# Router numerators folded into the state projection matmul, with per-batch PSUM banks, a DRAM round trip for the router rows and a transpose back before routing

A Trainium2 kernel in raw Bass, reviewed for correctness before it was run.

## The reference

~~~python
import numpy as np
import jax
import jax.numpy as jnp
def _softmax(x, axis=-1):
    return jax.nn.softmax(x, axis=axis)
def _gelu(x):
    return jax.nn.gelu(x, approximate=True)
def _silu(x):
    return jax.nn.silu(x)
def _sigmoid(x):
    return jax.nn.sigmoid(x)
def _layernorm(x, axis=-1, eps=1e-05):
    m = jnp.mean(x, axis=axis, keepdims=True)
    v = jnp.var(x, axis=axis, keepdims=True)
    return (x - m) / jnp.sqrt(v + eps)
def _scatter_add(tgt, idx, src, axis=0):
    return tgt.at[idx].add(src)
def _segment_sum(src, seg, n):
    return jax.ops.segment_sum(src, seg, n)
kernel_name = 'mk_prb_d1_jaxref_r4_eb16c9'
def setup_inputs(seed: int=0):
    np.random.seed(seed)
    _w = jnp.asarray
    def _L0_attn_setup():
        import jax, jax.numpy as jnp
        import numpy as np
        D_MODEL = 256
        STATE_DIM = 64
        BATCH = 4
        SEQ_LEN = 1024
        key = jax.random.key(seed)
        k_u, k_B, k_C = jax.random.split(key, 3)
        u = jax.random.normal(k_u, (BATCH, SEQ_LEN, D_MODEL), dtype=jnp.float32)
        log_lambda = jnp.linspace(2.94, 4.6, STATE_DIM, dtype=jnp.float32)
        B_w = jax.random.normal(k_B, (STATE_DIM, D_MODEL), dtype=jnp.float32) / np.sqrt(D_MODEL)
        C_w = jax.random.normal(k_C, (D_MODEL, STATE_DIM), dtype=jnp.float32) / np.sqrt(STATE_DIM)
        D = jnp.ones((D_MODEL,), dtype=jnp.float32)
        return {'u': u, 'log_lambda': log_lambda, 'B_w': B_w, 'C_w': C_w, 'D': D}
    _L0_attn_in = _L0_attn_setup()
    def _L0_ffn_setup():
        import jax, jax.numpy as jnp
        import numpy as np
        B, S, D, E, F = (4, 512, 256, 8, 1024)
        MIN_CAPACITY = 4
        def _make_waff():
            g = D // E
            scale = E / D
            w = np.zeros((E, D), np.float32)
            for i in range(E):
                w[i, i * g:(i + 1) * g] = scale
            return jnp.asarray(w)
        key = jax.random.key(seed)
        ks = jax.random.split(key, 6)
        inputs = jax.random.normal(ks[0], (B, S, D), dtype=jnp.float32)
        W1 = jax.random.normal(ks[1], (E, D, F), dtype=jnp.float32) * (1.0 / np.sqrt(D))
        b1 = jnp.zeros((E, F), dtype=jnp.float32)
        W2 = jax.random.normal(ks[2], (E, F, D), dtype=jnp.float32) * (1.0 / np.sqrt(F))
        b2 = jnp.zeros((E, D), dtype=jnp.float32)
        return {'inputs': inputs, 'waff': _make_waff(), 'W1': W1, 'b1': b1, 'W2': W2, 'b2': b2, 'affinity_threshold': jnp.float32(0.5)}
    _L0_ffn_in = _L0_ffn_setup()
    _d = {'L0_attn_u': _L0_attn_in['u'], 'L0_attn_log_lambda': _L0_attn_in['log_lambda'], 'L0_attn_B_w': _L0_attn_in['B_w'], 'L0_attn_C_w': _L0_attn_in['C_w'], 'L0_attn_D': _L0_attn_in['D'], 'L0_ffn_waff': _L0_ffn_in['waff'], 'L0_ffn_W1': _L0_ffn_in['W1'], 'L0_ffn_b1': _L0_ffn_in['b1'], 'L0_ffn_W2': _L0_ffn_in['W2'], 'L0_ffn_b2': _L0_ffn_in['b2'], 'L0_ffn_affinity_threshold': _L0_ffn_in['affinity_threshold']}
    _x0 = _d['L0_attn_u']
    _d['L0_attn_u'] = jax.random.normal(jax.random.fold_in(jax.random.key(seed), 1), (16, 512, 256), dtype=_x0.dtype)
    del _x0
    return _d
def reference(L0_attn_u, L0_attn_log_lambda, L0_attn_B_w, L0_attn_C_w, L0_attn_D, L0_ffn_waff, L0_ffn_W1, L0_ffn_b1, L0_ffn_W2, L0_ffn_b2, L0_ffn_affinity_threshold):
    def _L0_attn_ref(u, log_lambda, B_w, C_w, D):
        import jax, jax.numpy as jnp
        import numpy as np
        D_MODEL = 256
        STATE_DIM = 64
        BATCH = 4
        SEQ_LEN = 1024
        batch, seq_len, d = u.shape
        Bu = jnp.einsum('bld,nd->bln', u, B_w)
        lam = jax.nn.sigmoid(log_lambda)
        t = jnp.arange(seq_len, dtype=lam.dtype)
        kernel = lam[None, :] ** t[:, None]
        fft_len = 1
        while fft_len < 2 * seq_len:
            fft_len *= 2
        K_hat = jnp.fft.rfft(kernel, n=fft_len, axis=0)
        Bu_hat = jnp.fft.rfft(Bu, n=fft_len, axis=1)
        h_hat = K_hat[None, :, :] * Bu_hat
        h = jnp.fft.irfft(h_hat, n=fft_len, axis=1)[:, :seq_len, :]
        y = jnp.einsum('bln,dn->bld', h, C_w) + D * u
        return y
    def _L0_ffn_ref(inputs, waff, W1, b1, W2, b2, affinity_threshold):
        import jax, jax.numpy as jnp
        import numpy as np
        B, S, D, E, F = (4, 512, 256, 8, 1024)
        MIN_CAPACITY = 4
        def _make_waff():
            g = D // E
            scale = E / D
            w = np.zeros((E, D), np.float32)
            for i in range(E):
                w[i, i * g:(i + 1) * g] = scale
            return jnp.asarray(w)
        num = jnp.einsum('bsd,ed->bse', inputs, waff)
        x_norm = jnp.linalg.norm(inputs, axis=-1, keepdims=True)
        w_norm = jnp.linalg.norm(waff, axis=-1)
        aff = num / (x_norm * w_norm[None, None, :] + 1e-09)
        router_probs = jax.nn.softmax(aff, axis=-1)
        cap = jnp.floor(S * jax.nn.sigmoid(aff.mean() - affinity_threshold)).astype(jnp.int32)
        cap = jnp.minimum(jnp.maximum(cap, MIN_CAPACITY), S)
        tcr = jax.nn.one_hot(jnp.argmax(router_probs, axis=-1), E, dtype=inputs.dtype)
        order = jnp.argsort(-aff, axis=1)
        ranks = jnp.argsort(order, axis=1)
        ecr = (ranks < cap).astype(inputs.dtype)
        dispatch = tcr * ecr
        masks = jnp.moveaxis(dispatch, -1, 0)
        def body(acc, expert):
            W1e, b1e, W2e, b2e, me = expert
            xi = inputs * me[..., None]
            h = jax.nn.gelu(xi @ W1e + b1e, approximate=False)
            return (acc + (h @ W2e + b2e), None)
        out, _ = jax.lax.scan(body, jnp.zeros_like(inputs), (W1, b1, W2, b2, masks))
        return out
    x = L0_attn_u
    xn = _layernorm(x, axis=-1)
    x = x + _L0_attn_ref(xn, L0_attn_log_lambda, L0_attn_B_w, L0_attn_C_w, L0_attn_D) + _L0_ffn_ref(xn, L0_ffn_waff, L0_ffn_W1, L0_ffn_b1, L0_ffn_W2, L0_ffn_b2, L0_ffn_affinity_threshold)
    return x
_drawn_inputs = setup_inputs
def setup_inputs(seed=0):
    import zlib
    import numpy as np
    out = dict(_drawn_inputs(seed))
    spreads = {'L0_attn_D': (1.0, 0.2), 'L0_ffn_b1': (0.0, 0.302), 'L0_ffn_b2': (0.0, 0.1)}
    factors = {}
    for name, (base, spread) in spreads.items():
        noise = np.random.default_rng([zlib.crc32(name.encode()), seed]).standard_normal(out[name].shape)
        drawn = base * np.exp(spread * noise) if base else spread * noise
        out[name] = jnp.asarray(drawn.astype(out[name].dtype))
    for name, factor in factors.items():
        out[name] = (out[name] * factor).astype(out[name].dtype)
    return out
~~~

## The kernel before

This version passed the check below.

Parts that the change does not touch are left out, as marked.

~~~python
import concourse.bass as bass
from concourse import mybir
from contextlib import ExitStack
F32 = mybir.dt.float32
F16 = mybir.dt.float16
I32 = mybir.dt.int32
ACT = mybir.ActivationFunctionType
ALU = mybir.AluOpType
AX = mybir.AxisListType
RMAX = bass.bass_isa.ReduceOp.max
P = 128
def moe_ssm_kernel(nc, u, log_lambda, B_w, C_w, D_w, waff, W1, b1, W2, b2, threshold, out, xn_dram, base_dram):
    B, S, D = u.shape
    N = B_w.shape[0]
    E, _, F = W1.shape
    Q = S // P
    T = B * Q
    TOKENS = B * S
    K = D // P
    C = F // P
    W = 2 * P
    NT = TOKENS // W + E - 1
    NS = 2 * NT
    PAIRS = B // 2
    UW = K * F
    assert N == 64 and B * E == P and K * F == C * D
    EPS = 1e-5
    XS = 2.0 ** 11
    NEAR = -(2.0 ** -25)
    u_q = u.rearrange("b (q p) d -> b p q d", p=P)
    xn_q = xn_dram.rearrange("(b q p) d -> b p q d", p=P, q=Q)
    base_q = base_dram.rearrange("(b q p) d -> b p q d", p=P, q=Q)
    out_rows = out.rearrange("b s d -> (b s) d")
    w1_v = W1.rearrange("e (k p) f -> e p k f", p=P)
    w2_v = W2.rearrange("e (c p) d -> e p c d", p=P)
    with ExitStack() as ctx:
        def sb(name, cols, dt=F32, rows=P):
            return ctx.enter_context(nc.sbuf_tensor(name, [rows, cols], dt))
        def sem(name):
            return ctx.enter_context(nc.semaphore(name))
        def part_(t, off, n):
            return t[:, off:off + n]
        whi = sb("whi", 2 * E * UW, F16)
        wlo = sb("wlo", 2 * E * UW, F16)
        ring = sb("ring", 4 * UW)
        work = sb("work", 10 * Q * D)
        ident = sb("ident", P)
        ones = sb("ones", P)
        iota_f = sb("iota_f", P)
        pcol = sb("pcol", 2)
        bt = sb("bt", K * N)
        wat = sb("wat", K * E)
        ct = sb("ct", D)
        d_bc = sb("d_bc", D)
        c_bc = sb("c_bc", D)
        b1t = sb("b1t", E * C)
        lam = sb("lam", 4)
        small = sb("small", 64)
        lam_c = lam[:, 3:4]
        newt = sb("newt", 2 * Q)
        stats = sb("stats", 2 * Q * 6)
        exp_w = sb("exp_w", 2 * E, I32)
        exp_h = sb("exp_h", E, I32)
        tmp_i = sb("tmp_i", 2 * E, I32)
# ... lines 65 to 80 left out
        mv = [part_(mv_s, n * 4 * Q, 4 * Q) for n in range(2)]
        rstd = [part_(rstd_s, n * 2 * Q, 2 * Q) for n in range(2)]
        ve = [part_(ve_s, n * 2 * Q, 2 * Q) for n in range(2)]
        def part(t, off, n):
            return t[:, off:off + n]
        QD = Q * D
        xb = [part(work, n * QD, QD).rearrange("p (q d) -> p q d", q=Q) for n in range(4)]
        xnb = [part(work, (4 + n) * QD, QD).rearrange("p (q d) -> p q d", q=Q) for n in range(2)]
        xnt = [part(work, (6 + n) * QD, QD).rearrange("p (k s) -> p k s", k=K) for n in range(2)]
        hs = [part(work, 8 * QD + n * S, S) for n in range(2)]
        dxn = part(work, 9 * QD, QD).rearrange("p (q d) -> p q d", q=Q)
        iota_i = part(work, 9 * QD + 3 * D, P).bitcast(I32)
        idx_all = part(work, 9 * QD + P, NS).bitcast(I32)
        mask_slot = part(work, 9 * QD + P + NS, NS)
        tile_expert = part(work, 9 * QD + P + 2 * NS, NT).bitcast(I32)
        gb16 = part(work, 9 * QD + P + 2 * NS + NT, E * C).bitcast(F16)
        ones16 = part(work, 9 * QD + 2 * D, P // 2).bitcast(F16)
        tri16 = part(work, 9 * QD + 2 * D + P // 2, P // 2).bitcast(F16)
        raw = [part(ring, n * UW, UW) for n in range(4)]
        st_b = dxn.rearrange("p q d -> p (q d)")[0:N, 0:D]
        st_c = hs[0][:, 0:K * 2 * N].rearrange("p (k r n) -> p k r n", k=K, r=2)
        st_w = hs[1][0:E, 0:D]
        st_b1 = dxn.rearrange("p q d -> p (q d)")[0:E * C, D:D + P]
        st_b2 = hs[1][0:E, D:2 * D]
        watsq = dxn.rearrange("p q d -> p (q d)")[:, 2 * D:2 * D + K * E]
        TE = T * E
        aff, a_rows, eq_rows = [part(work, n * TE, TE) for n in range(3)]
        oh16 = part(work, 3 * TE, TE // 2).bitcast(F16)
        o = 3 * TE + TE // 2
        (best, rowmax, pos, hi_f, lo_f, tnum, mtok, xnorm, sq0, sq1, ratio) = [part(work, o + n * T, T) for n in range(11)]
        pos_i, hi_i, lo_i = [part(work, o + (11 + n) * T, T).bitcast(I32) for n in range(3)]
        o += 14 * T
        lo16 = part(work, o, T * P // 2).bitcast(F16).rearrange("p (t l) -> p t l", l=P)
        e16 = part(work, o + T * P // 2, T * NS // 2).bitcast(F16).rearrange("p (t j) -> p t j", j=NS)
        diff, cnt_e, scan_e, pos4, den = [part(work, o + n * TE, TE) for n in range(5)]
        v16 = part(ring, 4 * UW - T * NS, T * NS).bitcast(F16).rearrange("p (r t j) -> p r t j", r=2, j=NS)
        g_bc = part(ring, 0, E * D)
        tcmp = part(ring, E * D, NT * E)
        gelu_b = part(ring, E * D + NT * E, E * C)
        HW = C * W
        h32 = part(ring, E * D, HW)
        hpar = [part(ring, E * D + HW, HW), part(ring, E * D + 2 * HW, HW)]
        hhi = [x[:, 0:HW // 2].bitcast(F16) for x in hpar]
        hlo = [x[:, HW // 2:HW].bitcast(F16) for x in hpar]
        xg, bg, og, yr = [[part(work, (2 * m + n) * 2 * D, 2 * D) for n in range(2)] for m in range(4)]
        xhi, xlo = [[part(work, 16 * D + (2 * m + n) * D, D).bitcast(F16).rearrange("p (k t) -> p k t", k=K)
                     for n in range(2)] for m in range(2)]
        def psum(name, cols):
            return ctx.enter_context(nc.psum_tensor(name, [P, cols], F32))
        ps_t = psum("ps_t", 1024)
        ps_bu = psum("ps_bu", 512)
        ps_num = psum("ps_num", 512)
        ps_y = psum("ps_y", 1024)
        ps_s = psum("ps_s", 512)
        ps_g = psum("ps_g", 512)
        def y_bank(h, q):
            if h == 0:
                return ps_y[:, q * D:(q + 1) * D]
            return (ps_s, ps_g)[q // 2][:, q % 2 * D:(q % 2 + 1) * D]
        ps_h = [ps_t[:, 0:512], ps_t[:, 512:1024], ps_y[:, 0:512], ps_y[:, 512:1024]]
        CQ = C // 4
        QW = CQ * W
        ps_x = [ps_s, ps_g]
        ps_o = [ps_bu, ps_num]
        s = {n: sem(n) for n in (
            "params_in", "consts", "pe_const", "dve_const", "act_const",
            "x_in0", "x_in1", "x_in2", "x_in3", "w_in0", "w_in1", "w_in2", "w_in3",
            "stats", "std", "rstd_ok", "xn_ok", "xt_ok", "xt_out", "num_ok", "bu_ok", "scan_ok", "y_ok",
            "dx_ok", "base_ok", "xn_out0", "xn_out1", "base_out0", "base_out1", "base_out2", "base_out3",
            "wsum_ok", "wmax_ok", "wscale_ok", "whi_ok", "wlo_ok",
            "dve_chain", "r_pe", "r_act", "r_dve", "r_pool", "g_pe", "g_dve",
            "oh_pos", "inv_pe", "idx_ok", "m_ok",
            "gx0", "gx1", "gb0", "gb1", "sc0", "sc1", "ix", "ib",
            "f_xt", "f_xhi", "f_xlo", "f_h", "f_gelu", "f_hhi", "f_hlo", "f_y", "f_yr", "f_ym", "f_o",
            "gates", "cleared", "r_dve2", "r_pool2", "newton", "wchain", "ratio_c")}
        block = ctx.enter_context(nc.Block())
        x_in = [s[f"x_in{n}"] for n in range(4)]
        w_in = [s[f"w_in{n}"] for n in range(4)]
        xn_out = [s[f"xn_out{n}"] for n in range(2)]
        base_out = [s[f"base_out{n}"] for n in range(4)]
        def wait(eng, sm, v):
            if not (isinstance(v, int) and v <= 0):
                eng.wait_ge(sm, v)
        PARAMS = 10 * 16
        PEEL = 4
        assert NT % 2 == 1
        @block.sync
        def _(sp):
            def load(dst, src):
                sp.dma_start(dst, src).then_inc(s["params_in"], 16)
            for n in range(2):
                sp.dma_start(xb[n], u_q[n]).then_inc(x_in[n], 16)
            load(st_b, B_w)
            load(st_c[:, :, 0, :], C_w.rearrange("(k p) n -> p k n", p=P))
            load(st_c[:, :, 1, :], C_w.rearrange("(k p) n -> p k n", p=P))
            load(st_w, waff)
            load(st_b1, b1.rearrange("e (c f) -> (e c) f", f=P))
            load(st_b2, b2)
            load(lam[0:N, 0:1], log_lambda)
            load(lam[N:2 * N, 0:1], log_lambda)
            load(d_bc[:, :], D_w.partition_broadcast(P))
            load(thr_bc[:, :], threshold.partition_broadcast(P))
            for n in range(2, 4):
                sp.dma_start(xb[n], u_q[n]).then_inc(x_in[n], 16)
            def number(v, top):
                return v if isinstance(v, int) else sp.snap(v, min_val=0, max_val=top)
            def rows_out(bat, n, pair):
                b = number(bat, B - 1)
                done = bat + 1 if isinstance(bat, int) else sp.snap(bat + 1)
                sp.wait_ge(s["xn_ok"], done)
                sp.dma_start(xn_q[bass.ds(b, 1)].rearrange("a p q d -> (a p) q d"), xnb[n % 2]).then_inc(xn_out[n % 2], 16)
            def base_rows_out(bat, n):
                b = number(bat, B - 1)
                done = bat + 1 if isinstance(bat, int) else sp.snap(bat + 1)
                sp.wait_ge(s["base_ok"], done)
                sp.dma_start(base_q[bass.ds(b, 1)].rearrange("a p q d -> (a p) q d"), xb[n]).then_inc(base_out[n], 16)
            def rows_in(bat, n, left):
                b = number(bat, B - 1)
                left = left if isinstance(left, int) else sp.snap(left)
                sp.wait_ge(base_out[n], left)
                sp.dma_start(xb[n], u_q[bass.ds(b, 1)].rearrange("a p q d -> (a p) q d")).then_inc(x_in[n], 16)
            def weights_in(e, w, cut_before):
                e_, n = number(e, E - 1), cut_before[1]
                done = cut_before[0] if isinstance(cut_before[0], int) else sp.snap(cut_before[0])
                sp.wait_ge(s["wlo_ok"], done)
                src = (w1_v if w == 0 else w2_v)[bass.ds(e_, 1)].rearrange("a p k f -> (a p) k f")
                sp.dma_start(raw[n].rearrange("p (k f) -> p k f", k=K if w == 0 else C), src).then_inc(w_in[n], 16)
            def turn(i, first=False, last=False):
                for pr in range(2):
                    for h in range(2):
                        rows_out(i * 4 + (2 * pr + h), 2 * pr + h, None)
                    m = 2 - 2 * pr
                    if not (first and pr == 0):
                        for h in range(2):
                            base_rows_out(i * 4 + (2 * pr - 2 + h), m + h)
                        if not (last and pr == 1):
                            for h in range(2):
                                rows_in(i * 4 + (2 * pr + 2 + h), m + h, i * 16 + 16 * pr)
                    if not last:
                        for w in range(2):
                            weights_in(i * 2 + (pr + 2), w, (i * 4 + (2 * pr + w + 1), 2 * pr + w))
            turn(0, first=True)
            with sp.Fori(1, PAIRS // 2 - 1) as i:
                turn(i)
            turn(PAIRS // 2 - 1, last=True)
            for h in range(2):
                base_rows_out(B - 2 + h, 2 + h)
        @block.gpsimd
        def _(pool):
            g = nc.gpsimd
            link_n = [0]
            def link(ins):
                link_n[0] += 1
                ins.then_inc(s["r_pool"], 1)
                pool.wait_ge(s["r_pool"], link_n[0])
            link(g.memset(ident[:], 1.0))
            link(g.affine_select(out=ident[:], in_=ident[:], compare_op=ALU.is_equal, fill=0.0, base=0,
                                 pattern=[[-1, P]], channel_multiplier=1))
            link(g.memset(ones[:], 1.0))
            link(g.iota(iota_i[:], [[1, P]], base=0, channel_multiplier=0))
            link(g.tensor_copy(iota_f[:], iota_i[:]))
            link(g.iota(iota_i[:, 0:1], [[0, 1]], base=1, channel_multiplier=1))
            g.tensor_copy(pcol[:, 0:1], iota_i[:, 0:1]).then_inc(s["consts"], 1)
            pool.wait_ge(s["consts"], 1)
            def gate(before):
                wait(pool, s["gates"], before)
                g.tensor_tensor(cnt[:, 5:6], ones[:, 0:1], ones[:, 0:1], ALU.add).then_inc(s["gates"], 1)
            def weight_bound(uu, n):
                pool.wait_ge(s["wsum_ok"], uu + 1)
                gate(uu)
                g.partition_all_reduce(wmax[:, n:n + 1], wsum[:, n:n + 1], P, RMAX).then_inc(s["wmax_ok"], 1)
            def turn(i, last=False):
                for pr in range(2):
                    for h in range(2):
                        n = 2 * pr + h
                        bat = i * 4 + n
                        pool.wait_ge(s["xn_ok"], bat + 1)
                        wait(pool, s["dx_ok"], bat * 2)
                        g.tensor_tensor(dxn, xnb[h], d_bc[:].rearrange("p (a d) -> p a d", a=1).to_broadcast([P, Q, D]),
                                        ALU.mult).then_inc(s["dx_ok"], 1)
# ... lines 261 to 281 left out
            g.affine_select(out=tri16, in_=ones16, compare_op=ALU.is_gt, fill=0.0, base=0,
                            pattern=[[1, P]], channel_multiplier=-1).then_inc(s["r_pool2"], 1)
            pool.wait_ge(s["r_dve"], 2)
            g.partition_all_reduce(small[:, 56:64], small[:, 48:56], P, RMAX).then_inc(s["r_pool2"], 1)
            pool.wait_ge(s["idx_ok"], 1)
            for p in range(2):
                g.memset(xg[p], 0.0)
                g.memset(bg[p], 0.0).then_inc(s["cleared"], 1)
            pool.wait_ge(s["cleared"], 2)
            bound = pool.to_reg(TOKENS - 1)
            def is_tile(j):
# ... lines 293 to 344 left out
        def _(act):
            a = nc.scalar
            def wload(e, w, slot):
                v = (w1_v if w == 0 else w2_v)[bass.ds(e, 1)].rearrange("a p k f -> (a p) k f")
                dst = raw[slot].rearrange("p (k f) -> p k f", k=K if w == 0 else C)
                act.dma_start(dst, v).then_inc(w_in[slot], 16)
            for n in range(4):
                wload(n // 2, n % 2, n)
            act.wait_ge(s["params_in"], PARAMS)
            a.activation(lam[:, 1:2], lam[:, 0:1], ACT.Exp, scale=-1.0).then_inc(s["act_const"], 1)
            act.wait_ge(s["pe_const"], 5)
            a.activation(small[:, 0:E], ps_g[:, 0:E], ACT.Sqrt).then_inc(s["act_const"], 1)
            def deviation(pair, pr):
                act.wait_ge(s["stats"], pair + 1)
                a.activation(rstd[pr], ve[pr], ACT.Sqrt).then_inc(s["std"], 1)
            def weight_sums(pair, pr, loads):
                for w in range(2):
                    n = 2 * pr + w
                    act.wait_ge(w_in[n], loads)
                    a.activation(whi[:, bass.ds((pair * 2 + w) * UW, UW)], raw[n], ACT.Abs,
                                 accum_out=wsum[:, n:n + 1]).then_inc(s["wsum_ok"], 1)
            def turn(i, first=False, last=False):
                for pr in range(2):
                    pair = i * 2 + pr
                    for h in range(2):
                        for k in range(K):
                            m = (2 * pr + h) * K + k
                            act.wait_ge(s["xt_ok"], i * (4 * K) + (m + 1))
                            if not (first and pr == 0):
                                act.wait_ge(s["bu_ok"], pair)
                            a.copy(xnt[h][:, k, :], ps_t[:, k * S:(k + 1) * S]).then_inc(s["xt_out"], 1)
                    for w in range(2):
                        n = 2 * pr + w
                        uu = i * 4 + n
                        act.wait_ge(s["wscale_ok"], uu + 1)
                        a.activation(whi[:, bass.ds(uu * UW, UW)], raw[n], ACT.Copy,
                                     scale=scale_w[:, bass.ds(uu, 1)]).then_inc(s["whi_ok"], 1)
                    if not (last and pr == 1):
                        weight_sums(pair + 1, 1 - pr, i * 16 + 16 * (1 + pr))
                        deviation(pair + 1, 1 - pr)
            deviation(0, 0)
            weight_sums(0, 0, 16)
            turn(0, first=True)
            with act.Fori(1, PAIRS // 2 - 1) as i:
                turn(i)
            turn(PAIRS // 2 - 1, last=True)
            act.wait_ge(s["r_dve"], 1)
            a.activation(sq0, xnorm, ACT.Sqrt).then_inc(s["r_act"], 1)
            act.wait_ge(s["wlo_ok"], 2 * E)
            a.activation(gelu_b, b1t[:, :], ACT.Gelu).then_inc(s["r_act"], 1)
            act.wait_ge(s["r_dve"], 4)
            a.activation(small[:, 20:21], small[:, 19:20], ACT.Exp, scale=-1.0).then_inc(s["r_act"], 1)
            def split_x(j, p):
                act.wait_ge(s["f_xt"], j + 1)
                if not (isinstance(j, int) and j < 2):
                    act.wait_ge(s["f_h"], (j - 1) * 4)
                a.activation(xhi[p].rearrange("p k t -> p (k t)"), ps_x[p][:, 0:K * W], ACT.Copy,
                             scale=XS).then_inc(s["f_xhi"], 1)
            def hidden(j):
                e = act.value_load(tile_expert[0:1, bass.ds(j, 1)], min_val=0, max_val=E - 1)
                for qt in range(4):
                    act.wait_ge(s["f_h"], j * 4 + (1 + qt))
                    if not (isinstance(j, int) and j < 1):
                        act.wait_ge(s["f_hlo"], (j - 1) * 4 + (1 + qt))
                    for c in range(qt * CQ, (qt + 1) * CQ):
                        ins = a.activation(h32[:, c * W:(c + 1) * W], ps_h[qt][:, c % CQ * W:(c % CQ + 1) * W], ACT.Gelu,
                                           bias=b1t[:, bass.ds(e * C + c, 1)], scale=inv_in[:, bass.ds(e, 1)])
                    ins.then_inc(s["f_gelu"], 1)
            act.wait_ge(s["idx_ok"], 1)
            def step(j, p):
                split_x(j + 1, 1 - p)
# ... lines 416 to 424 left out
        def _(pe):
# ... lines 426 to 433 left out
            for k in range(K):
                last = t.transpose(ps_s[:, 384 + k * E:384 + (k + 1) * E], st_w[:, k * P:(k + 1) * P], ident[0:E, 0:E])
            last.then_inc(s["pe_const"], 1)
            t.transpose(ps_g[:, 64:64 + E * C], st_b1, ident[0:E * C, 0:E * C]).then_inc(s["pe_const"], 1)
            t.matmul(ps_g[:, 128:128 + D], ones[0:E, :], st_b2, start=True, stop=True).then_inc(s["pe_const"], 1)
            pe.wait_ge(s["dve_const"], 1)
            for k in range(K):
                last = t.matmul(ps_g[:, 0:E], ones[:], watsq[:, k * E:(k + 1) * E], start=(k == 0), stop=(k == K - 1))
            last.then_inc(s["pe_const"], 1)
            def turn(i):
                for pr in range(2):
                    pair = i * 2 + pr
                    for h in range(2):
                        bat = i * 4 + (2 * pr + h)
                        pe.wait_ge(s["xn_ok"], bat + 1)
                        for k in range(K):
                            if not (isinstance(i, int) and i == 0 and pr == 0 and h == 0):
                                pe.wait_ge(s["xt_out"], bat * K + (k + 1 - K))
                            for q in range(Q):
                                last = t.transpose(ps_t[:, k * S + q * P:k * S + (q + 1) * P],
                                                   xnb[h][:, q, k * P:(k + 1) * P], ident[:])
                            last.then_inc(s["xt_ok"], 1)
                    for h in range(2):
                        bat = i * 4 + (2 * pr + h)
                        pe.wait_ge(s["xt_out"], bat * K + K)
                        for q in range(Q):
                            for k in range(K):
                                last = t.matmul(ps_num[:, bass.ds(bat * E + q * B * E, E)],
                                                xnt[h][:, k, q * P:(q + 1) * P], wat[:, k * E:(k + 1) * E],
                                                start=(k == 0), stop=(k == K - 1))
                        last.then_inc(s["num_ok"], 1)
                        if h == 0 and not (isinstance(i, int) and i == 0 and pr == 0):
                            pe.wait_ge(s["scan_ok"], pair)
                        for k in range(K):
                            last = t.matmul(ps_bu[h * N:(h + 1) * N, :], bt[:, k * N:(k + 1) * N], xnt[h][:, k, :],
                                            start=(k == 0), stop=(k == K - 1))
                    last.then_inc(s["bu_ok"], 1)
                    pe.wait_ge(s["scan_ok"], pair + 1)
                    for h in range(2):
                        bat = i * 4 + (2 * pr + h)
                        if not (isinstance(i, int) and i == 0 and pr == 0):
                            pe.wait_ge(s["base_ok"], bat - 1)
                        for q in range(Q):
                            last = t.matmul(y_bank(h, q), hs[pr][h * N:(h + 1) * N, q * P:(q + 1) * P],
                                            ct[h * N:(h + 1) * N, :], start=True, stop=True)
                        last.then_inc(s["y_ok"], 1)
            pe.wait_ge(s["dve_const"], 2)
            turn(0)
            with pe.Fori(1, PAIRS // 2) as i:
                turn(i)
            pe.wait_ge(s["oh_pos"], 1)
            pe.wait_ge(s["r_pool2"], 1)
            t.matmul(ps_s[:, 0:TE], tri16, oh16, start=True, stop=True)
            t.matmul(ps_bu[:, 0:TE], ones16, oh16, start=True, stop=True).then_inc(s["r_pe"], 1)
            pe.wait_ge(s["g_dve"], 1)
            for e in range(E):
                if e >= 2:
                    pe.wait_ge(s["g_dve"], e)
                dst = (ps_g, ps_num)[e % 2][:, 0:D]
                for c in range(C):
                    n = e * C + c
                    w2h = whi[:, (2 * e + 1) * UW + c * D:(2 * e + 1) * UW + (c + 1) * D]
                    w2l = wlo[:, (2 * e + 1) * UW + c * D:(2 * e + 1) * UW + (c + 1) * D]
                    gh = gb16[:, n:n + 1].to_broadcast([P, P])
                    gl = gb16[:, E * C + n:E * C + n + 1].to_broadcast([P, P])
                    t.matmul(dst, gh, w2h, start=(c == 0), stop=False)
                    t.matmul(dst, gh, w2l, start=False, stop=False)
# ... lines 501 to 503 left out
            for q in range(Q):
                last = t.transpose(ps_t[:, q * P:(q + 1) * P], aff[:, q * P:(q + 1) * P], ident[:])
            last.then_inc(s["r_pe"], 1)
            t.matmul(ps_y[:, 0:1], ones[:], small[:, 16:17], start=True, stop=True).then_inc(s["r_pe"], 1)
            pe.wait_ge(s["oh_pos"], 2)
            for tt in range(T):
# ... lines 510 to 579 left out
        def _(dve):
# ... lines 581 to 586 left out
            def power_of_two(dst, src, n, exps):
# ... lines 588 to 590 left out
                link(v.tensor_scalar(dst.bitcast(I32), exps, 23, None, ALU.logical_shift_left))
            def stats_of(pair, nb, first):
                pr = nb // 2
                for h in range(2):
# ... lines 595 to 597 left out
                    else:
                        dve.wait_ge(x_in[n], first)
                    for q in range(Q):
                        c = (h * Q + q) * 6
                        last = v.bn_stats(stats[:, c:c + 6], xb[n][:, q, :])
                last.then_inc(s["r_dve2"], 1)
                dve.wait_ge(s["r_dve2"], pair * 2 + 1)
                v.memset(cnt[:, 4:5], 0.0)
                for c in range(2 * Q):
                    last = v.bn_aggr(mv[pr][:, 2 * c:2 * c + 2], stats[:, c * 6:(c + 1) * 6])
                last.then_inc(s["r_dve2"], 1)
                dve.wait_ge(s["r_dve2"], pair * 2 + 2)
                v.tensor_scalar(ve[pr], mv[pr].rearrange("p (t m) -> p t m", m=2)[:, :, 1],
                                EPS, None, ALU.add).then_inc(s["stats"], 1)
            def rstd_of(pair, pr):
# ... lines 613 to 626 left out
                v.tensor_tensor(newt[:, :], mv[pr].rearrange("p (t m) -> p t m", m=2)[:, :, 1], r_,
                                ALU.mult).then_inc(s["ratio_c"], 1)
                dve.wait_ge(s["ratio_c"], pair + 1)
                v.tensor_tensor(ratio_all[:, bass.ds(pair * (2 * Q), 2 * Q)], newt[:, :], r_, ALU.mult)
            def weight_scales(pair, pr):
                for w in range(2):
# ... lines 633 to 643 left out
                    v.tensor_scalar(scale_w[:, bass.ds(uu, 1)].bitcast(I32), ex, 23, None,
                                    ALU.logical_shift_left).then_inc(s["wscale_ok"], 1)
            def add_y(bat, n):
                dve.wait_ge(s["y_ok"], bat + 1)
                dve.wait_ge(s["dx_ok"], bat * 2 + 2)
                xf = xb[n].rearrange("p q d -> p (q d)")
                if n % 2 == 0:
                    v.tensor_tensor(xf, ps_y[:, :], xf, ALU.add).then_inc(s["base_ok"], 1)
                else:
                    v.tensor_tensor(xf[:, 0:2 * D], ps_s[:, 0:2 * D], xf[:, 0:2 * D], ALU.add)
                    v.tensor_tensor(xf[:, 2 * D:4 * D], ps_g[:, 0:2 * D], xf[:, 2 * D:4 * D],
                                    ALU.add).then_inc(s["base_ok"], 1)
            def turn(i, first=False, last=False):
                for pr in range(2):
                    pair = i * 2 + pr
                    for h in range(2):
                        n = 2 * pr + h
                        bat = i * 4 + n
                        if not (first and pr == 0):
                            dve.wait_ge(s["xt_ok"], (bat - 1) * K)
                            dve.wait_ge(s["dx_ok"], (bat - 2) * 2 + 1)
                            dve.wait_ge(xn_out[h], pair * 16)
                        for q in range(Q):
                            tt = h * Q + q
                            ins = v.tensor_scalar(xnb[h][:, q, :], xb[n][:, q, :], mv[pr][:, 2 * tt:2 * tt + 1],
                                                  rstd[pr][:, tt:tt + 1], ALU.subtract, ALU.mult)
                        ins.then_inc(s["xn_ok"], 1)
                    if not (first and pr == 0):
                        for h in range(2):
                            add_y(i * 4 + (2 * pr - 2 + h), 2 - 2 * pr + h)
                    dve.wait_ge(s["bu_ok"], pair + 1)
                    v.tensor_tensor_scan(hs[pr], lam_c.to_broadcast([P, S]), ps_bu[:, :], 0.0, ALU.mult,
                                         ALU.add).then_inc(s["scan_ok"], 1)
                    for w in range(2):
                        n = 2 * pr + w
                        uu = i * 4 + n
                        dve.wait_ge(s["whi_ok"], uu + 1)
                        v.scalar_tensor_tensor(out=wlo[:, bass.ds(uu * UW, UW)], in0=raw[n],
                                               scalar=scale_w[:, bass.ds(uu, 1)], in1=whi[:, bass.ds(uu * UW, UW)],
                                               op0=ALU.mult, op1=ALU.subtract).then_inc(s["wlo_ok"], 1)
                    if not (last and pr == 1):
                        stats_of(pair + 1, 2 * (1 - pr), i * 16 + 16 * (1 + pr))
                        weight_scales(pair + 1, 1 - pr)
                        rstd_of(pair + 1, 1 - pr)
            stats_of(0, 0, None)
            dve.wait_ge(s["pe_const"], 2)
            v.tensor_copy(bt[:, :], ps_s[:, 0:K * N])
            v.tensor_copy(ct[:, :], ps_s[:, 128:128 + D])
            link(v.tensor_copy(wat[:, :], ps_s[:, 384:384 + K * E]))
            v.tensor_tensor(watsq, wat[:, :], wat[:, :], ALU.mult).then_inc(s["dve_const"], 1)
            dve.wait_ge(s["pe_const"], 5)
            dve.wait_ge(s["act_const"], 1)
            link(v.tensor_scalar(lam[:, 2:3], lam[:, 1:2], 1.0, None, ALU.add))
            link(v.reciprocal(lam[:, 3:4], lam[:, 2:3]))
            dve.wait_ge(s["act_const"], 2)
            v.tensor_copy(b1t[:, :], ps_g[:, 64:64 + E * C])
            v.tensor_copy(c_bc[:, :], ps_g[:, 128:128 + D])
            link(v.tensor_scalar(small[:, 8:16], small[:, 0:8], 1e-30, None, ALU.max))
            link(v.reciprocal(small[:, 24:32], small[:, 8:16]))
            link(v.tensor_tensor(small[:, 32:40], small[:, 24:32], ps_g[:, 0:E], ALU.mult))
            link(v.tensor_tensor(small[:, 8:16], small[:, 0:8], small[:, 32:40], ALU.add))
            link(v.tensor_scalar(wnorm[:, :], small[:, 8:16], 0.5, None, ALU.mult))
            v.memset(cnt[:, 0:1], 0.0).then_inc(s["dve_const"], 1)
            rstd_of(0, 0)
            weight_scales(0, 0)
            turn(0, first=True)
            with dve.Fori(1, PAIRS // 2 - 1) as i:
                turn(i)
            turn(PAIRS // 2 - 1, last=True)
            for h in range(2):
                add_y(B - 2 + h, 2 + h)
            for n in range(4):
                dve.wait_ge(base_out[n], 16 * (B // 4))
            for n in range(2):
                dve.wait_ge(xn_out[n], 16 * (B // 2))
            dve.wait_ge(s["num_ok"], B)
            def te(x):
                return x.rearrange("p (t e) -> p t e", e=E)
            def bt_(x):
                return x.rearrange("p (t a) -> p t a", a=1).to_broadcast([P, T, E])
            def be_(x):
                return x.rearrange("p (a e) -> p a e", a=1).to_broadcast([P, T, E])
            link(v.tensor_copy(xnorm.rearrange("p (q b) -> p q b", q=Q), ratio_all[:, :].rearrange("p (b q) -> p q b", q=Q)))
            v.tensor_scalar(cnt[:, 1:2], cnt[:, 0:1], 1.0, None, ALU.add).then_inc(s["r_dve"], 1)
            dve.wait_ge(s["r_act"], 1)
            link(v.tensor_scalar(sq1, sq0, 1e-30, None, ALU.max))
            link(v.reciprocal(ratio, sq1))
            link(v.tensor_tensor(sq1, ratio, xnorm, ALU.mult))
# ... lines 732 to 735 left out
            link(v.reciprocal(diff, den))
            link(v.tensor_tensor(aff, ps_num[:, 0:TE], diff, ALU.mult))
            link(v.tensor_reduce(rowmax, te(aff), AX.X, ALU.max))
            link(v.tensor_tensor(te(diff), te(aff), bt_(rowmax), ALU.subtract))
# ... lines 740 to 746 left out
            v.tensor_scalar(cnt[:, 1:2], cnt[:, 0:1], 1.0, None, ALU.add).then_inc(s["r_dve"], 1)
            dve.wait_ge(s["r_pool2"], 2)
            ew = exp_w[:, :].rearrange("p (e w) -> p e w", w=2)
            link(v.tensor_scalar(tmp_i[:, 0:E], ew[:, :, 0], -1.0, 254.0 - 11.0, ALU.mult, ALU.add))
# ... lines 751 to 872 left out
            dve.wait_ge(s["inv_pe"], 2)
            v.tensor_copy(mask_slot, ps_s[:, 256:256 + NS]).then_inc(s["idx_ok"], 1)
            gb = [s["gb0"], s["gb1"]]
            sc = [s["sc0"], s["sc1"]]
# ... lines 877 to 928 left out
_INS = ["L0_attn_u", "L0_attn_log_lambda", "L0_attn_B_w", "L0_attn_C_w", "L0_attn_D", "L0_ffn_waff",
        "L0_ffn_W1", "L0_ffn_b1", "L0_ffn_W2", "L0_ffn_b2", "L0_ffn_affinity_threshold"]
def kernel(**inputs):
# ... lines 932 to 934 left out
    nc = _bacc.Bacc("TRN2", target_bir_lowering=False, num_devices=1)
    arrays, args = {}, []
    for name in _INS:
        a = _np.ascontiguousarray(inputs[name])
        if a.ndim == 0:
            a = a.reshape(1)
        arrays[name] = a
        args.append(nc.dram_tensor(name, a.shape, F32, kind="ExternalInput").ap())
    shape = inputs["L0_attn_u"].shape
    out = nc.dram_tensor("out", shape, F32, kind="ExternalOutput").ap()
    rows = [shape[0] * shape[1], shape[2]]
    xn = nc.dram_tensor("xn_rows", rows, F32).ap()
    base = nc.dram_tensor("base_rows", rows, F32).ap()
    moe_ssm_kernel(nc, *args, out, xn, base)
    r = _run(nc, [arrays], core_ids=[0])
    return r.results[0]["out"]
~~~

## The change

The router's dot products used to take eight narrow matmuls per batch. The change appends the router weights to the B projection as eight extra stationary columns, so one matmul per contraction block yields 64 state rows and 8 router rows for a batch. Each batch of a pair gets its own PSUM bank and scan. ScalarE copies the router rows into spare partitions of the scan buffer and SP stores them to DRAM. After the last pair they are reloaded as a [128, 512] tile and transposed into `ps_num`, in the layout that the routing code already reads.

~~~diff
--- before.py
+++ after.py
@@ -8,9 +8,9 @@
 ALU = mybir.AluOpType
 AX = mybir.AxisListType
 RMAX = bass.bass_isa.ReduceOp.max
 P = 128
-def moe_ssm_kernel(nc, u, log_lambda, B_w, C_w, D_w, waff, W1, b1, W2, b2, threshold, out, xn_dram, base_dram):
+def moe_ssm_kernel(nc, u, log_lambda, B_w, C_w, D_w, waff, W1, b1, W2, b2, threshold, out, xn_dram, base_dram, num_dram):
     B, S, D = u.shape
     N = B_w.shape[0]
     E, _, F = W1.shape
     Q = S // P
@@ -29,8 +29,9 @@
     NEAR = -(2.0 ** -25)
     u_q = u.rearrange("b (q p) d -> b p q d", p=P)
     xn_q = xn_dram.rearrange("(b q p) d -> b p q d", p=P, q=Q)
     base_q = base_dram.rearrange("(b q p) d -> b p q d", p=P, q=Q)
+    num_q = num_dram.rearrange("(b e) s -> b e s", e=E)
     out_rows = out.rearrange("b s d -> (b s) d")
     w1_v = W1.rearrange("e (k p) f -> e p k f", p=P)
     w2_v = W2.rearrange("e (c p) d -> e p c d", p=P)
     with ExitStack() as ctx:
@@ -47,10 +48,11 @@
         ident = sb("ident", P)
         ones = sb("ones", P)
         iota_f = sb("iota_f", P)
         pcol = sb("pcol", 2)
-        bt = sb("bt", K * N)
-        wat = sb("wat", K * E)
+        NE = N + E
+        bwt = sb("bwt", K * NE)
+        bwk = bwt[:, :].rearrange("p (k n) -> p k n", k=K)
         ct = sb("ct", D)
         d_bc = sb("d_bc", D)
         c_bc = sb("c_bc", D)
         b1t = sb("b1t", E * C)
@@ -89,8 +91,9 @@
         xnt = [part(work, (6 + n) * QD, QD).rearrange("p (k s) -> p k s", k=K) for n in range(2)]
         hs = [part(work, 8 * QD + n * S, S) for n in range(2)]
         dxn = part(work, 9 * QD, QD).rearrange("p (q d) -> p q d", q=Q)
         iota_i = part(work, 9 * QD + 3 * D, P).bitcast(I32)
+        num_rows = part(work, 6 * QD, S)
         idx_all = part(work, 9 * QD + P, NS).bitcast(I32)
         mask_slot = part(work, 9 * QD + P + NS, NS)
         tile_expert = part(work, 9 * QD + P + 2 * NS, NT).bitcast(I32)
         gb16 = part(work, 9 * QD + P + 2 * NS + NT, E * C).bitcast(F16)
@@ -132,8 +135,9 @@
         ps_num = psum("ps_num", 512)
         ps_y = psum("ps_y", 1024)
         ps_s = psum("ps_s", 512)
         ps_g = psum("ps_g", 512)
+        bu_bank = [ps_bu, ps_num]
         def y_bank(h, q):
             if h == 0:
                 return ps_y[:, q * D:(q + 1) * D]
             return (ps_s, ps_g)[q // 2][:, q % 2 * D:(q % 2 + 1) * D]
@@ -151,9 +155,9 @@
             "dve_chain", "r_pe", "r_act", "r_dve", "r_pool", "g_pe", "g_dve",
             "oh_pos", "inv_pe", "idx_ok", "m_ok",
             "gx0", "gx1", "gb0", "gb1", "sc0", "sc1", "ix", "ib",
             "f_xt", "f_xhi", "f_xlo", "f_h", "f_gelu", "f_hhi", "f_hlo", "f_y", "f_yr", "f_ym", "f_o",
-            "gates", "cleared", "r_dve2", "r_pool2", "newton", "wchain", "ratio_c")}
+            "gates", "num_out", "num_back", "num_t", "cleared", "r_dve2", "r_pool2", "newton", "wchain", "ratio_c")}
         block = ctx.enter_context(nc.Block())
         x_in = [s[f"x_in{n}"] for n in range(4)]
         w_in = [s[f"w_in{n}"] for n in range(4)]
         xn_out = [s[f"xn_out{n}"] for n in range(2)]
@@ -198,8 +202,13 @@
                 b = number(bat, B - 1)
                 left = left if isinstance(left, int) else sp.snap(left)
                 sp.wait_ge(base_out[n], left)
                 sp.dma_start(xb[n], u_q[bass.ds(b, 1)].rearrange("a p q d -> (a p) q d")).then_inc(x_in[n], 16)
+            def num_out(bat, h):
+                b = number(bat, B - 1)
+                done = bat + 1 if isinstance(bat, int) else sp.snap(bat + 1)
+                sp.wait_ge(s["num_ok"], done)
+                sp.dma_start(num_q[bass.ds(b, 1)].rearrange("a e s -> (a e) s"), hs[h][N:NE, :]).then_inc(s["num_out"], 16)
             def weights_in(e, w, cut_before):
                 e_, n = number(e, E - 1), cut_before[1]
                 done = cut_before[0] if isinstance(cut_before[0], int) else sp.snap(cut_before[0])
                 sp.wait_ge(s["wlo_ok"], done)
@@ -215,15 +224,20 @@
                             base_rows_out(i * 4 + (2 * pr - 2 + h), m + h)
                         if not (last and pr == 1):
                             for h in range(2):
                                 rows_in(i * 4 + (2 * pr + 2 + h), m + h, i * 16 + 16 * pr)
+                    for h in range(2):
+                        num_out(i * 4 + (2 * pr + h), h)
                     if not last:
                         for w in range(2):
                             weights_in(i * 2 + (pr + 2), w, (i * 4 + (2 * pr + w + 1), 2 * pr + w))
             turn(0, first=True)
             with sp.Fori(1, PAIRS // 2 - 1) as i:
                 turn(i)
             turn(PAIRS // 2 - 1, last=True)
+            sp.wait_ge(s["num_out"], 16 * B)
+            sp.wait_ge(s["bu_ok"], B)
+            sp.dma_start(num_rows, num_dram).then_inc(s["num_back"], 16)
             for h in range(2):
                 base_rows_out(B - 2 + h, 2 + h)
         @block.gpsimd
         def _(pool):
@@ -370,10 +384,15 @@
                         for k in range(K):
                             m = (2 * pr + h) * K + k
                             act.wait_ge(s["xt_ok"], i * (4 * K) + (m + 1))
                             if not (first and pr == 0):
-                                act.wait_ge(s["bu_ok"], pair)
+                                act.wait_ge(s["bu_ok"], i * 4 + (2 * pr + h - 1))
                             a.copy(xnt[h][:, k, :], ps_t[:, k * S:(k + 1) * S]).then_inc(s["xt_out"], 1)
+                    for h in range(2):
+                        act.wait_ge(s["bu_ok"], i * 4 + (2 * pr + h + 1))
+                        if not (first and pr == 0):
+                            act.wait_ge(s["num_out"], i * 64 + 16 * (2 * pr + h - 1))
+                        a.copy(hs[h][N:NE, :], bu_bank[h][N:NE, :]).then_inc(s["num_ok"], 1)
                     for w in range(2):
                         n = 2 * pr + w
                         uu = i * 4 + n
                         act.wait_ge(s["wscale_ok"], uu + 1)
@@ -455,33 +474,34 @@
                             last.then_inc(s["xt_ok"], 1)
                     for h in range(2):
                         bat = i * 4 + (2 * pr + h)
                         pe.wait_ge(s["xt_out"], bat * K + K)
-                        for q in range(Q):
-                            for k in range(K):
-                                last = t.matmul(ps_num[:, bass.ds(bat * E + q * B * E, E)],
-                                                xnt[h][:, k, q * P:(q + 1) * P], wat[:, k * E:(k + 1) * E],
-                                                start=(k == 0), stop=(k == K - 1))
-                        last.then_inc(s["num_ok"], 1)
-                        if h == 0 and not (isinstance(i, int) and i == 0 and pr == 0):
-                            pe.wait_ge(s["scan_ok"], pair)
+                        if not (isinstance(i, int) and i == 0 and pr == 0):
+                            pe.wait_ge(s["scan_ok"], bat - 1)
+                            pe.wait_ge(s["num_ok"], bat - 1)
                         for k in range(K):
-                            last = t.matmul(ps_bu[h * N:(h + 1) * N, :], bt[:, k * N:(k + 1) * N], xnt[h][:, k, :],
+                            last = t.matmul(bu_bank[h][0:NE, :], bwk[:, k, :], xnt[h][:, k, :],
                                             start=(k == 0), stop=(k == K - 1))
-                    last.then_inc(s["bu_ok"], 1)
-                    pe.wait_ge(s["scan_ok"], pair + 1)
+                        last.then_inc(s["bu_ok"], 1)
                     for h in range(2):
                         bat = i * 4 + (2 * pr + h)
                         if not (isinstance(i, int) and i == 0 and pr == 0):
                             pe.wait_ge(s["base_ok"], bat - 1)
+                        pe.wait_ge(s["scan_ok"], bat + 1)
                         for q in range(Q):
-                            last = t.matmul(y_bank(h, q), hs[pr][h * N:(h + 1) * N, q * P:(q + 1) * P],
-                                            ct[h * N:(h + 1) * N, :], start=True, stop=True)
+                            last = t.matmul(y_bank(h, q), hs[h][0:N, q * P:(q + 1) * P], ct[0:N, :],
+                                            start=True, stop=True)
                         last.then_inc(s["y_ok"], 1)
             pe.wait_ge(s["dve_const"], 2)
             turn(0)
             with pe.Fori(1, PAIRS // 2) as i:
                 turn(i)
+            pe.wait_ge(s["num_back"], 16)
+            pe.wait_ge(s["scan_ok"], B)
+            pe.wait_ge(s["num_ok"], B)
+            for q in range(Q):
+                last = t.transpose(ps_num[:, q * P:(q + 1) * P], num_rows[:, q * P:(q + 1) * P], ident[:])
+            last.then_inc(s["num_t"], 1)
             pe.wait_ge(s["oh_pos"], 1)
             pe.wait_ge(s["r_pool2"], 1)
             t.matmul(ps_s[:, 0:TE], tri16, oh16, start=True, stop=True)
             t.matmul(ps_bu[:, 0:TE], ones16, oh16, start=True, stop=True).then_inc(s["r_pe"], 1)
@@ -670,11 +690,12 @@
                         ins.then_inc(s["xn_ok"], 1)
                     if not (first and pr == 0):
                         for h in range(2):
                             add_y(i * 4 + (2 * pr - 2 + h), 2 - 2 * pr + h)
-                    dve.wait_ge(s["bu_ok"], pair + 1)
-                    v.tensor_tensor_scan(hs[pr], lam_c.to_broadcast([P, S]), ps_bu[:, :], 0.0, ALU.mult,
-                                         ALU.add).then_inc(s["scan_ok"], 1)
+                    for h in range(2):
+                        dve.wait_ge(s["bu_ok"], i * 4 + (2 * pr + h + 1))
+                        v.tensor_tensor_scan(hs[h][0:N, :], lam_c[0:N, :].to_broadcast([N, S]), bu_bank[h][0:N, :], 0.0,
+                                             ALU.mult, ALU.add).then_inc(s["scan_ok"], 1)
                     for w in range(2):
                         n = 2 * pr + w
                         uu = i * 4 + n
                         dve.wait_ge(s["whi_ok"], uu + 1)
@@ -686,12 +707,12 @@
                         weight_scales(pair + 1, 1 - pr)
                         rstd_of(pair + 1, 1 - pr)
             stats_of(0, 0, None)
             dve.wait_ge(s["pe_const"], 2)
-            v.tensor_copy(bt[:, :], ps_s[:, 0:K * N])
+            v.tensor_copy(bwk[:, :, 0:N], ps_s[:, 0:K * N].rearrange("p (k n) -> p k n", k=K))
             v.tensor_copy(ct[:, :], ps_s[:, 128:128 + D])
-            link(v.tensor_copy(wat[:, :], ps_s[:, 384:384 + K * E]))
-            v.tensor_tensor(watsq, wat[:, :], wat[:, :], ALU.mult).then_inc(s["dve_const"], 1)
+            link(v.tensor_copy(bwk[:, :, N:NE], ps_s[:, 384:384 + K * E].rearrange("p (k n) -> p k n", k=K)))
+            v.tensor_tensor(watsq.rearrange("p (k n) -> p k n", k=K), bwk[:, :, N:NE], bwk[:, :, N:NE], ALU.mult).then_inc(s["dve_const"], 1)
             dve.wait_ge(s["pe_const"], 5)
             dve.wait_ge(s["act_const"], 1)
             link(v.tensor_scalar(lam[:, 2:3], lam[:, 1:2], 1.0, None, ALU.add))
             link(v.reciprocal(lam[:, 3:4], lam[:, 2:3]))
@@ -715,9 +736,9 @@
             for n in range(4):
                 dve.wait_ge(base_out[n], 16 * (B // 4))
             for n in range(2):
                 dve.wait_ge(xn_out[n], 16 * (B // 2))
-            dve.wait_ge(s["num_ok"], B)
+            dve.wait_ge(s["num_t"], 1)
             def te(x):
                 return x.rearrange("p (t e) -> p t e", e=E)
             def bt_(x):
                 return x.rearrange("p (t a) -> p t a", a=1).to_broadcast([P, T, E])
@@ -944,7 +965,8 @@
     out = nc.dram_tensor("out", shape, F32, kind="ExternalOutput").ap()
     rows = [shape[0] * shape[1], shape[2]]
     xn = nc.dram_tensor("xn_rows", rows, F32).ap()
     base = nc.dram_tensor("base_rows", rows, F32).ap()
-    moe_ssm_kernel(nc, *args, out, xn, base)
+    num = nc.dram_tensor("router_rows", [shape[0] * inputs["L0_ffn_waff"].shape[0], shape[1]], F32).ap()
+    moe_ssm_kernel(nc, *args, out, xn, base, num)
     r = _run(nc, [arrays], core_ids=[0])
     return r.results[0]["out"]
~~~

## The check

The check is the build for the chip, then a run in the instruction-level simulator with its race detector on. The run must end, and the outputs must be finite and agree with the reference within bounds. The ways it can end:

A. it passes
B. a data race: two accesses to the same memory (SBUF, PSUM or DRAM) that nothing orders, a PSUM bank conflict among them
C. a semaphore race: a wait that different increments can meet, or an increment or clear that is not ordered with a wait and can change what the wait sees
D. deadlock or hang: instructions wait on each other for ever, whether the build finds the cycle, the simulator stops, or the run times out
E. NaN or inf turns up in an output or on the way
F. wrong values: finite, but they differ from the reference by more than the check allows
G. a read of memory that was never written or still holds another tile's data, or an access out of bounds
H. the build refuses the kernel: no space, an operand or instruction that the hardware rules do not allow, or a check of the builder such as low-precision accumulation
I. the chip stops the program with an error

## The review, before the run

Numbers used: B=16, S=512, N=64, E=8, NE=72, K=2, QD=1024.

**Layout: safe.** `bwk[:, k, :]` is [128, 72], so the output is `bu_bank[h][0:72, :]`, one full bank. DRAM row b*8+e comes back as a partition. The transpose puts it at column q*128 + b*8 + e, as the old `bat * E + q * B * E` did.

**PSUM banks, PE against readers: safe.** The next write to bank h waits for `scan_ok` and `num_ok` at `bat - 1`. Both now count batches, so that value means batch bat-2 has been read. The final transposes wait for both at B.

**PSUM, ACT beside DVE: some doubt.** The scan reads partitions 0–63 while `a.copy` reads 64–71 of the same bank, with nothing ordering them. These are different quadrants, which the Trainium skill's page "PSUM — Partial Sum Buffer" says may be accessed together. A checker working on whole banks would object.

**xnt: safe.** The ACT refill waits for `bu_ok` at bat-1, the last reader of `xnt[h]`.

**hs rows 0–63: safe.** The buffer is now indexed by h and reused every pair. DVE runs `add_y` for the previous pair before the scan, and it waits for `y_ok`, so PE has finished reading. PE waits for `scan_ok` at bat+1 before y. The staging in `hs` was consumed by `pe_const` 5, which ACT has waited for.

**Tail: safe.** SP waits for `num_out` at 256, all sixteen stores, and for `bu_ok` at 16 before overwriting `xnt[0]` with `num_rows`. DVE waits for `num_t`, which also covers the later `lo16` and `e16` aliases of `num_rows` and `hs`.

**Deadlock: none found.** SP's new wait on `num_ok` precedes `weights_in`, whose `wlo_ok` wait already comes later in the ACT and DVE chain. `rows_in` for the next pair is issued before it.

**hs rows 64–71: least trust.** ACT writes them and an SP DMA reads them. Reuse is guarded by `act.wait_ge(s["num_out"], i * 64 + 16 * (2 * pr + h - 1))`. One semaphore serves both h slots.

Take batch 2 (i=0, pr=1, h=0), where ACT waits for 16. ACT has already raised `num_ok` to 2, so SP may have issued the stores of batches 0 and 1. SP does not wait for the first before issuing the second.

The value 16 should mean that batch 0 has left `hs[0]`. It can also come from some increments of batch 0's store plus some of batch 1's. ACT would then overwrite rows still being read.

The h=1 wait shares the semaphore in the same way. Batch 3 waits for 32, but batch 2's store can already be in flight, and SP does not wait for `num_out` between batch 1's store and batch 2's. The pattern repeats in every later pair.

The Trainium skill's page "DMA: Bandwidth & Descriptors" says completion is not FIFO per issuing engine, and that two DMAs in flight must not share a semaphore when one is waited for individually. No other edge closes this: ACT's remaining waits concern PE, DVE and loads, none of which depends on the earlier store.

The visible older code keeps one semaphore per slot, as in `xn_out0`/`xn_out1`, `base_out0..3` and `x_in0..3`. `params_in` is shared, but its waiters take the full total. `num_out` at 256 is sound for the same reason; the intermediate values are not.

A detector could report this as the ambiguous wait or as the unordered write over the DMA's read. The ambiguous wait is the more direct finding. If same-queue DMAs were modelled as completing in order, the kernel would pass.

**Build and numerics: little risk.** Start partitions are 0 and 64, the products are the same fp32 sums, and every byte read was written. `bt` and `wat` have no remaining visible uses.

Chances: A 22%, B 13%, C 57%, D 2%, E 0.5%, F 1.5%, G 1%, H 2.5%, I 0.5%.

Forecast: C

## The result

The version failed with a semaphore race.

~~~text
SemaphoreRace: Activation (I-915) waits for semaphore $167 num_out >= 16, which can be met by SP (I-71) (incremented it to 16) and also by SP (I-73) (incremented it to 32): on hardware the wait may pass after either.
~~~

## The repair

A later version passed the same check. Against the failing version:

~~~diff
--- before.py
+++ after.py
@@ -150,19 +150,19 @@
             "params_in", "consts", "pe_const", "dve_const", "act_const",
             "x_in0", "x_in1", "x_in2", "x_in3", "w_in0", "w_in1", "w_in2", "w_in3",
             "stats", "std", "rstd_ok", "xn_ok", "xt_ok", "xt_out", "num_ok", "bu_ok", "scan_ok", "y_ok",
             "dx_ok", "base_ok", "xn_out0", "xn_out1", "base_out0", "base_out1", "base_out2", "base_out3",
             "wsum_ok", "wmax_ok", "wscale_ok", "whi_ok", "wlo_ok",
             "dve_chain", "r_pe", "r_act", "r_dve", "r_pool", "g_pe", "g_dve",
             "oh_pos", "inv_pe", "idx_ok", "m_ok",
             "gx0", "gx1", "gb0", "gb1", "sc0", "sc1", "ix", "ib",
             "f_xt", "f_xhi", "f_xlo", "f_h", "f_gelu", "f_hhi", "f_hlo", "f_y", "f_yr", "f_ym", "f_o",
-            "gates", "num_out", "num_back", "num_t", "cleared", "r_dve2", "r_pool2", "newton", "wchain", "ratio_c")}
+            "gates", "num_out0", "num_out1", "num_back", "num_t", "cleared", "r_dve2", "r_pool2", "newton", "wchain", "ratio_c")}
         block = ctx.enter_context(nc.Block())
         x_in = [s[f"x_in{n}"] for n in range(4)]
         w_in = [s[f"w_in{n}"] for n in range(4)]
         xn_out = [s[f"xn_out{n}"] for n in range(2)]
         base_out = [s[f"base_out{n}"] for n in range(4)]
         def wait(eng, sm, v):
             if not (isinstance(v, int) and v <= 0):
                 eng.wait_ge(sm, v)
         PARAMS = 10 * 16
@@ -201,19 +201,19 @@
             def rows_in(bat, n, left):
                 b = number(bat, B - 1)
                 left = left if isinstance(left, int) else sp.snap(left)
                 sp.wait_ge(base_out[n], left)
                 sp.dma_start(xb[n], u_q[bass.ds(b, 1)].rearrange("a p q d -> (a p) q d")).then_inc(x_in[n], 16)
             def num_out(bat, h):
                 b = number(bat, B - 1)
                 done = bat + 1 if isinstance(bat, int) else sp.snap(bat + 1)
                 sp.wait_ge(s["num_ok"], done)
-                sp.dma_start(num_q[bass.ds(b, 1)].rearrange("a e s -> (a e) s"), hs[h][N:NE, :]).then_inc(s["num_out"], 16)
+                sp.dma_start(num_q[bass.ds(b, 1)].rearrange("a e s -> (a e) s"), hs[h][N:NE, :]).then_inc(s[f"num_out{h}"], 16)
             def weights_in(e, w, cut_before):
                 e_, n = number(e, E - 1), cut_before[1]
                 done = cut_before[0] if isinstance(cut_before[0], int) else sp.snap(cut_before[0])
                 sp.wait_ge(s["wlo_ok"], done)
                 src = (w1_v if w == 0 else w2_v)[bass.ds(e_, 1)].rearrange("a p k f -> (a p) k f")
                 sp.dma_start(raw[n].rearrange("p (k f) -> p k f", k=K if w == 0 else C), src).then_inc(w_in[n], 16)
             def turn(i, first=False, last=False):
                 for pr in range(2):
                     for h in range(2):
@@ -228,19 +228,20 @@
                     for h in range(2):
                         num_out(i * 4 + (2 * pr + h), h)
                     if not last:
                         for w in range(2):
                             weights_in(i * 2 + (pr + 2), w, (i * 4 + (2 * pr + w + 1), 2 * pr + w))
             turn(0, first=True)
             with sp.Fori(1, PAIRS // 2 - 1) as i:
                 turn(i)
             turn(PAIRS // 2 - 1, last=True)
-            sp.wait_ge(s["num_out"], 16 * B)
+            for h in range(2):
+                sp.wait_ge(s[f"num_out{h}"], 16 * (B // 2))
             sp.wait_ge(s["bu_ok"], B)
             sp.dma_start(num_rows, num_dram).then_inc(s["num_back"], 16)
             for h in range(2):
                 base_rows_out(B - 2 + h, 2 + h)
         @block.gpsimd
         def _(pool):
             g = nc.gpsimd
             link_n = [0]
             def link(ins):
@@ -384,19 +385,19 @@
                         for k in range(K):
                             m = (2 * pr + h) * K + k
                             act.wait_ge(s["xt_ok"], i * (4 * K) + (m + 1))
                             if not (first and pr == 0):
                                 act.wait_ge(s["bu_ok"], i * 4 + (2 * pr + h - 1))
                             a.copy(xnt[h][:, k, :], ps_t[:, k * S:(k + 1) * S]).then_inc(s["xt_out"], 1)
                     for h in range(2):
                         act.wait_ge(s["bu_ok"], i * 4 + (2 * pr + h + 1))
                         if not (first and pr == 0):
-                            act.wait_ge(s["num_out"], i * 64 + 16 * (2 * pr + h - 1))
+                            act.wait_ge(s[f"num_out{h}"], i * 32 + 16 * pr)
                         a.copy(hs[h][N:NE, :], bu_bank[h][N:NE, :]).then_inc(s["num_ok"], 1)
                     for w in range(2):
                         n = 2 * pr + w
                         uu = i * 4 + n
                         act.wait_ge(s["wscale_ok"], uu + 1)
                         a.activation(whi[:, bass.ds(uu * UW, UW)], raw[n], ACT.Copy,
                                      scale=scale_w[:, bass.ds(uu, 1)]).then_inc(s["whi_ok"], 1)
                     if not (last and pr == 1):
                         weight_sums(pair + 1, 1 - pr, i * 16 + 16 * (1 + pr))
~~~

## Why

The new router path stores eight rows per batch from `hs[h][N:NE, :]` to DRAM. ScalarE refills those rows two batches later. The guard on the refill is `act.wait_ge(s["num_out"], i * 64 + 16 * (2 * pr + h - 1))`, and both slots' stores raise that one semaphore: `hs[h][N:NE, :]).then_inc(s["num_out"], 16)`.

This guard asks for 16 in one place only. In `turn(0, first=True)` the wait is skipped for `pr == 0`. For `pr` = 1, `h` = 0 it is 0 + 16 * (2 + 0 - 1) = 16, and for `h` = 1 it is 32. Later trips ask for 48 and more. So the wait in the message guards the copy of batch 2, which overwrites `hs[0]` rows of batch 0.

Before that wait, in code order:

1. ScalarE copies the router rows of batches 0 and 1, raising `num_ok` to 1 and then 2.
2. SP waits for `num_ok` >= 1 and stores batch 0. This is the increment to 16.
3. SP waits for `num_ok` >= 2 and stores batch 1. This is the increment to 32. SP does not wait for batch 0's store in between.
4. ScalarE reaches the wait for 16.

Both stores can be in flight at step 4. The wait is meant to say that batch 0 has left `hs[0]`. Increments of batch 1's store can supply the count instead, which the tool states as "may pass after either".

By the same counting the `h` = 1 wait is ambiguous. ScalarE raises `num_ok` to 3 just before waiting for 32, so batch 2's store can be issued by then, and SP does not wait for `num_out` in between. In the next turn batch 4 waits for 64 - 16 = 48 while batches 2 and 3 may both be open. The tool names only the first wait; these others were not reported.

The repair splits the semaphore by slot. Two lines remove the fault: `.then_inc(s[f"num_out{h}"], 16)` on the store and `act.wait_ge(s[f"num_out{h}"], i * 32 + 16 * pr)` on the refill. Before batch 4i + 2pr + h, slot h has had 2i + pr stores, so the awaited value is 16 * (2i + pr), the full total issued on that semaphore. The slot's next store needs `num_ok` at bat + 1, and that increment comes from the copy behind this very wait. No other DMA can contribute, so the wait has one meaning. This is a cure, since it restores the missing order between a store's read and the next write of the same rows.

The declaration of `num_out0` and `num_out1` only supplies the names. SP's final wait changes from `16 * B` = 256 to 128 on each semaphore because of the split. The old form was sound, since it took the total of all sixteen stores. The repair leaves the PSUM banks, the scans, the transposes and the DRAM layout alone, and the repaired version passed, so none of them caused this failure.

The evidence does not settle whether the rows would be corrupted in a real run. That depends on how long a store is open compared with ScalarE's work before the next copy.

## On a chip

It can do harm: the Trainium skill's page "DMA: Bandwidth & Descriptors" says an SP-issued DMA on k engines adds 16 - k to its semaphore at once, and with eight partitions on the SBUF side k is at most 8, so issuing two stores can already give 16 before any data has landed. ScalarE could then overwrite rows still being read, and finite but wrong router rows would reach DRAM. This rests on that page and the code; it was not run on a chip, and ScalarE's other work between the copies may often hide it.

## The review in hindsight

The review forecast the right letter and named the wait that the tool reported. The deciding step was working the expression out for batch 2 to get 16, and then asking which DMAs could be open there: "SP does not wait for the first before issuing the second." It also compared the new semaphore with the older per-slot ones such as `xn_out0`/`xn_out1`, which is the form the repair takes. It rightly separated the final wait for 256, which takes the full total, from the intermediate values.

Its doubt about ScalarE and VectorE in one PSUM bank is closed, as far as this check goes, by the repaired version: it keeps that arrangement and passed.

One number would have made the argument firmer. The store covers eight partitions, so by the page it cites at least 8 of each 16 increments can arrive at once. The review spoke only of "some increments".

## What to carry to other kernels

When a change adds DMA stores from alternating buffers, list every DMA that can be in flight on the semaphore at each wait. An intermediate count on a semaphore shared by two open DMAs does not say which one finished; the total of every DMA that can have been issued on it by then says that all have. Use one semaphore per buffer slot, and check that the slot's next DMA cannot be issued until the wait has passed.
